# A change to a kernel

A Trainium2 kernel in raw Bass. Each change is traced through the code before it is run; then its result is given, and at the end why.

## The inputs

From the reference program:

~~~python
kernel_name = 'mk_decoder_postln_d1_seqx_r8_88cdb5'
~~~

The reference program's inputs, by name, type and shape:

~~~text
x: float32 [8, 256, 128]
ctx_1024: float32 [8, 512, 128]
L0_attn_ln_gamma: float32 [128]
L0_attn_ln_beta: float32 [128]
L0_attn_w_qkv: float32 [128, 3072]
L0_attn_w_out: float32 [1024, 128]
L0_attn_log_temp: float32 [1]
L0_xattn_Wq: float32 [128, 128]
L0_xattn_bq: float32 [128]
L0_xattn_Wk: float32 [128, 128]
L0_xattn_bk: float32 [128]
L0_xattn_Wv: float32 [128, 128]
L0_xattn_bv: float32 [128]
L0_xattn_ln_gamma: float32 [128]
L0_xattn_ln_beta: float32 [128]
L0_ffn_W1: float32 [512, 128]
L0_ffn_b1: float32 [512]
L0_ffn_W2: float32 [128, 512]
L0_ffn_b2: float32 [128]
~~~

## The kernel

This version passes the check below. Parts that the changes do not touch are left out, as marked.

~~~python
from contextlib import ExitStack
import numpy as np
import concourse.bass as bass
from concourse import mybir
F32, BF16 = mybir.dt.float32, mybir.dt.bfloat16
I16, U16, I32 = mybir.dt.int16, mybir.dt.uint16, mybir.dt.int32
ALU = mybir.AluOpType
ACT = mybir.ActivationFunctionType
AX = mybir.AxisListType
P = 128
B, N, D = 8, 256, 128
S = 512
HEADS, DH = 16, 64
INNER = HEADS * DH
TOK = B * N
TILES = TOK // P
OFFSET = 129.0
GROUPS = HEADS // 4
UNIT = 1024
BANK = 512
HID = 512
HC = HID // P
XHEADS = 16
XDH = D // XHEADS
EPS = 1e-5
TINY = 1e-8
STAGES = 4
KB = 512
FLOOR = -0.5 + 2.0 ** -16
GROW = float(np.nextafter(np.float32(127.25 / 127), np.float32(0)))
FINE = 2.0 ** 14
def head_of(g, pos):
    return 4 * g + 2 * (pos % 2) + pos // 2
def decoder_layer(nc, x, ctx_in, at_g, at_b, w_qkv, w_out, log_temp, x_wq, x_bq, x_wk, x_bk, x_wv,
# ... lines 35 to 37 left out
    with ctx:
        ctx.enter_context(nc.allow_non_contiguous_dma(reason="small vectors"))
        mem = ctx.enter_context(nc.sbuf_tensor("mem", [P, 200 * KB], BF16))
        def at(kb, shape, dt):
            n = int(np.prod(shape)) * (2 if dt in (F32, I32) else 1)
            start = int(kb * KB)
            v = mem[:, start:start + n]
            if dt != BF16:
                v = v.bitcast(dt)
            if len(shape) > 1:
                names = "abcd"[:len(shape)]
                v = v.rearrange(f"p ({' '.join(names)}) -> p {' '.join(names)}",
                                **{c: s for c, s in zip(names[1:], shape[1:])})
            return v
        def sb(name, shape, dt=F32):
            return ctx.enter_context(nc.sbuf_tensor(name, shape, dt))
        ps = ctx.enter_context(nc.psum_tensor("ps", [P, 8, BANK], F32))
        def sem(name):
            if name not in sems:
                sems[name] = ctx.enter_context(nc.semaphore(name))
            return sems[name]
# ... lines 59 to 75 left out
        w1_n = at(12, [HC, D], BF16)
        w2_n = at(13, [HID], BF16)
# ... lines 78 to 83 left out
        a1 = at(132, [B, D], F32)
        cs_T = at(136, [1, D], F32)[0:B]
        r2 = at(137, [1, D], F32)[0:B]
        bkv = at(138, [2, D], F32)[0:B]
        bv_sel = at(140, [B, D], F32)[0:B]
        bk_sel = at(144, [B, D], F32)[0:B]
        cs_sel = at(148, [B, B], F32)
        ctx_sum = at(150, [B, D], F32)
        xw_T = at(157.5, [2, D], F32)
# ... lines 93 to 115 left out
        def o_pair(bb, u):
            return o_fv[:, bb, u // 2, (u % 2) * UNIT:(u % 2 + 1) * UNIT]
# ... lines 118 to 141 left out
        ident_b = sb("ident_b", [P, P], BF16)
        ones_b = sb("ones_b", [3, P], BF16)
        w1T = sb("w1T", [P, HID], BF16)
        w2T = sb("w2T", [P, HC, D], BF16)
        fold1 = sb("fold1", [P, 8, P], I16)
        fold2 = fold1[:, :, 0:DH]
        diag = fold1[:].bitcast(F32).rearrange("p (k x) n -> p k (x n)", x=2)
# ... lines 149 to 185 left out
        def col(name):
            names.setdefault(name, len(names))
            assert len(names) <= 64
            return c[:, names[name]:names[name] + 1]
        block = ctx.enter_context(nc.Block())
        QKV_UNITS = 12
        QKV_MAX_DVE = (3, 7, 11)
        QKV_CODE_DVE = (2, 5, 8, 11)
        DOT_UNITS = 8
        DOT_MAX_DVE = (3, 7)
        QKV_MAX_RING = 4
        QKV_RING = 3
        DOT_RING = 4
        def rank(u, mine):
            return sum(1 for k in range(u + 1) if k in mine)
        def split(n, dve):
            return [u for u in range(n) if u not in dve], list(dve)
        @block.sync
        def _(sp):
# ... lines 205 to 212 left out
            def stage_group(phase, grp, slot):
                sp.wait_ge(sem(f"dots_{phase}_unit"), 2 * grp + 2)
                sp.dma_start(stage[:, slot], qk_g[:, grp]).then_inc(sem(f"staged_{phase}{slot}"), 16)
# ... lines 216 to 223 left out
            def transpose_group(grp, slot):
                sp.wait_ge(sem("fine"), 2 * grp + 6)
                sp.dma_start_transpose(
                    t_g[:, grp], fine_ring[:, slot].rearrange("p c n -> p (c n)").bitcast(BF16),
                ).then_inc(sem(f"transposed{slot}"), 16)
            sp.wait_ge(sem("xm_whole"), 1)
            sp.dma_start(m_dram, xm).then_inc(sem("xm_saved"), 16)
            sp.wait_ge(sem("dots_max_unit"), B * DOT_UNITS + 2 * STAGES)
            for s in range(STAGES):
                stage_group("codes", s, s)
# ... lines 234 to 241 left out
            def stage_v(b, h):
                sp.wait_ge(sem("av_group"), b * 4 + 12)
                sp.dma_start(v_stage[:, h], v_b[:, b]).then_inc(sem(f"v_staged{h}"), 16)
            for s in range(2):
                transpose_group(B * GROUPS - STAGES + s, s % 2)
            sp.wait_ge(sem("dots_codes_unit"), B * DOT_UNITS + 2 * STAGES)
            sp.dma_start(w_out_again, w_out.rearrange("(j p) d -> p j d", p=P)).then_inc(sem("w_out_again"), 16)
            sp.wait_ge(sem("exp_done"), B * DOT_UNITS + 4)
            for h in range(2):
                stage_v(h, h)
# ... lines 252 to 270 left out
        def _(pool):
            pl = nc.gpsimd
            count = [0]
            def link(ins):
                ins.then_inc(sem("pool_chain"), 1)
                count[0] += 1
                pool.wait_ge(sem("pool_chain"), count[0])
# ... lines 278 to 291 left out
            pl.memset(s512[:], float(S))
            pl.tensor_scalar(ident_b[:], ident[:], 1.0, 0.0, ALU.mult, ALU.add).then_inc(sem("consts"), 1)
            pl.memset(run_max, 0.0).then_inc(sem("run_max_zero"), 1)
            link(pl.memset(cs_sel, 0.0))
# ... lines 296 to 326 left out
            pl.tensor_tensor(xm, xm, ident[:].rearrange("p (o d) -> p o d", o=1).to_broadcast((P, B, D)),
                             ALU.add).then_inc(sem("xm_whole"), 1)
            pool.wait_ge(sem("xbv_ready"), 1)
            rest = xbv_col
            for k in range(3):
# ... lines 332 to 355 left out
            for slot in range(2):
                pool.wait_ge(sem(f"transposed{slot}"), 16 + 16 * B * GROUPS // 2)
            with pool.Fori(0, B // 2) as bb:
                for h in range(2):
# ... lines 360 to 367 left out
            def x1_beta(q):
                pool.wait_ge(sem("x1_part"), q + 1)
                pl.tensor_tensor(x1b[:, 4 * q:4 * q + 4], x1[:, 4 * q:4 * q + 4],
                                 gb_x[:, 1:2].to_broadcast((P, 4, D)), ALU.add).then_inc(sem("x1b_ready"), 1)
            def gamma_n2(q):
                pool.wait_ge(sem("n2_ready"), q + 1)
                pl.tensor_tensor(t1[:, 4 * q:4 * q + 4], t2[:, 4 * q:4 * q + 4],
                                 gb_x[:, 0:1].to_broadcast((P, 4, D)), ALU.mult).then_inc(sem("n2_scaled"), 1)
            def x2_b2(q):
                pool.wait_ge(sem("x2_ready"), q + 1)
                pl.tensor_tensor(x2b[:, 4 * q:4 * q + 4], x2[:, 4 * q:4 * q + 4],
                                 b2_b.to_broadcast((P, 4, D)), ALU.add).then_inc(sem("x2b_ready"), 1)
# ... lines 380 to 388 left out
        def _(pe):
            te = nc.tensor
            def mm(o_, l_, r_, start=True, stop=True):
                return te.matmul(o_, l_, r_, start=start, stop=stop)
            n_across = [0]
            def across(bank, src, n):
                n_across[0] += 1
                pe.wait_ge(sem("diagonals"), n_across[0])
                for k in range(0, n, 4):
                    m = min(4, n - k)
                    last = mm(ps[:, bank + k // 4, 0:m * P],
                              ones[:], src[:, k:k + m].rearrange("p k n -> p (k n)"))
                last.then_inc(sem("across"), 1)
            pe.wait_ge(sem("consts"), 1)
            across(7, diag6, 2)
# ... lines 404 to 417 left out
            last.then_inc(sem("gram_ps"), 1)
            pe.wait_ge(sem("xw_T"), 1)
            across(6, diag6[:, 2:6], 4)
            across(7, diag, 1)
            pe.wait_ge(sem("gram_ready"), 1)
            pe.wait_ge(sem("ctx_sum"), 1)
            for b in range(B):
                last = mm(ps[0:B, 4, 0:D], cs_sel[:, b], ctx_sum[:, b], b == 0, b == B - 1)
            last.then_inc(sem("cs_ps"), 1)
            pe.wait_ge(sem("cs_T"), 1)
            te.transpose(ps[:, 5, 0:B], cs_T[:, 0], ident[0:B, 0:B]).then_inc(sem("cs_T_ps"), 1)
            pe.wait_ge(sem("hT_ready"), 2)
            for half in range(2):
                mm(ps[:, half, :], cs_T[:, 0], bv_sel[:, 4 * half:4 * half + 4].rearrange("p b d -> p (b d)"),
                   True, False)
                for b in range(4 * half, 4 * half + 4):
                    last = mm(ps[:, half, (b % 4) * P:(b % 4 + 1) * P], gram[:, b], xw_T[:, 1], False, b % 4 == 3)
            last.then_inc(sem("a1_ps"), 1)
            pe.wait_ge(sem("cs_col"), 1)
            mm(ps[0:B, 4, 0:D], cs_col[:], xw_T[:, 1], True, False)
            mm(ps[0:B, 4, 0:D], s512[:], bkv[0:1, 1], False, True).then_inc(sem("r2_ps"), 1)
            w5 = w_codes.rearrange("p (s g j c) -> p s g j c", s=3, g=GROUPS, j=2)
            w_v = w_codes[:, 2 * INNER:3 * INNER]
            hT_t = hT_codes.rearrange("p (g k n) -> p g k n", g=GROUPS, k=4)
            def qkv_unit(gi, u, slot):
                for k in range(2):
                    if u < 8:
                        jj, kind, half = u // 4, (u // 2) % 2, u % 2
                        tok = half * UNIT + k * BANK
                        last = mm(ps[:, 2 * slot + k, :], w5[:, kind, gi, jj], hT_codes[:, tok:tok + BANK])
                    else:
                        last = mm(ps[:, 2 * slot + k, :], hT_t[:, gi, u - 8], w_v[:, k * BANK:(k + 1) * BANK])
                return last
            def free_slot(i, u, n, ring, dve, act_sem, dve_sem):
                acts, dves = split(n, dve)
                old = u - ring
                back = 1 if old < 0 else 0
                old %= n
                if old in dves:
                    pe.wait_ge(sem(dve_sem), (i + 1 - back) * len(dves) + rank(old, dves))
                else:
                    pe.wait_ge(sem(act_sem), (i + 1 - back) * len(acts) + rank(old, acts))
            pe.wait_ge(sem("a1_ready"), 1)
            pe.wait_ge(sem("r2_ready"), 1)
            pe.wait_ge(sem("w_codes"), 1)
            pe.wait_ge(sem("hT_codes"), 1)
            pe.wait_ge(sem("h_scale"), 1)
            with pe.Fori(0, GROUPS) as gi:
                for u in range(QKV_UNITS):
                    free_slot(gi, u, QKV_UNITS, QKV_MAX_RING, QKV_MAX_DVE, "qkv_max_act", "qkv_max_dve")
                    qkv_unit(gi, u, u % QKV_MAX_RING).then_inc(sem("qkv_max_unit"), 1)
            free_slot(GROUPS - 1, QKV_UNITS - 1 + QKV_MAX_RING, QKV_UNITS, QKV_MAX_RING, QKV_MAX_DVE,
                      "qkv_max_act", "qkv_max_dve")
            for half in range(2):
                mm(ps[:, 6 + half, :], xw_T[:, 0], a1[:, 4 * half:4 * half + 4].rearrange("p b d -> p (b d)"),
                   True, False)
                for b in range(4 * half, 4 * half + 4):
                    last = mm(ps[:, 6 + half, (b % 4) * P:(b % 4 + 1) * P], bk_sel[:, b], r2[:, 0],
                              False, b % 4 == 3)
            last.then_inc(sem("kv_ps"), 1)
            pe.sem_inc(sem("dots_max_unit"), 2 * STAGES)
            across(5, diag, 1)
            with pe.Fori(0, GROUPS) as gi:
                for u in range(QKV_UNITS):
                    free_slot(gi, u, QKV_UNITS, QKV_RING, QKV_CODE_DVE, "qkv_code_act", "qkv_code_dve")
                    qkv_unit(gi, u, u % QKV_RING).then_inc(sem("qkv_code_unit"), 1)
            pe.wait_ge(sem("kv_ready"), 2)
            pe.wait_ge(sem("xbq_loaded"), 16)
            for u in range(QKV_UNITS - 2, QKV_UNITS):
                free_slot(GROUPS - 1, u + QKV_RING, QKV_UNITS, QKV_RING, QKV_CODE_DVE,
                          "qkv_code_act", "qkv_code_dve")
            for half in range(2):
                rhs = kvm[:, 4 * half:4 * half + 4].rearrange("p b d -> p (b d)")
                mm(ps[:, 6 + half, :], xw_n[:, 0], rhs)
            for b in range(B):
                last = mm(ps[:, 5, b:b + 1], kvm[:, b], xbq_col[:])
            last.then_inc(sem("xm_ps"), 1)
            pe.wait_ge(sem("mlp_codes"), 1)
            b3 = ps[:, 3].bitcast(BF16).rearrange("p (k n) -> p k n", n=P)
            for k in range(HC):
                te.transpose(b3[:, k], w1_n[:, k], ident_b[:])
            for k in range(HC):
                last = te.transpose(b3[:, 4 + k], w2_n[:, k * P:(k + 1) * P], ident_b[:])
            last.then_inc(sem("mlp_T_ps"), 1)
            def dots_unit(u, slot):
                cq, st = u % 2, stage[:, u // 2]
                for pos in (0, 2, 1, 3):
                    part = slice(DH * (pos // 2), DH * (pos // 2) + DH)
                    last = mm(ps[:, 2 * slot + pos // 2, (pos % 2) * N:(pos % 2 + 1) * N],
                              st[part, pos % 2, cq * P:(cq + 1) * P], st[part, 2 + pos % 2, :])
                return last
            pe.wait_ge(sem("mlp_T"), 1)
            with pe.Fori(0, B) as b:
                for u in range(DOT_UNITS):
                    if u % 2 == 0:
                        pe.wait_ge(sem(f"staged_max{u // 2}"), b * 16 + 16)
                    free_slot(b, u, DOT_UNITS, DOT_RING, DOT_MAX_DVE, "dots_max_act", "dots_max_dve")
                    dots_unit(u, u % DOT_RING).then_inc(sem("dots_max_unit"), 1)
            pe.wait_ge(sem("xbv_parts"), 1)
            free_slot(B - 1, DOT_UNITS - 1 + DOT_RING, DOT_UNITS, DOT_RING, DOT_MAX_DVE,
                      "dots_max_act", "dots_max_dve")
            te.transpose(ps[0:3 * B, 6, 0:D], xbv_parts[:].rearrange("p k b -> p (k b)"), ident[:])\
                .then_inc(sem("xbv_T_ps"), 1)
            pe.sem_inc(sem("dots_codes_unit"), 2 * STAGES)
            pe.sem_inc(sem("av_group"), 16)
            pe.sem_inc(sem("y_ready_u"), 3)
            across(7, diag, 1)
            with pe.Fori(0, B) as b:
                for u in range(DOT_UNITS):
                    if u % 2 == 0:
                        pe.wait_ge(sem(f"staged_codes{u // 2}"), b * 16 + 16)
                    pe.wait_ge(sem("y_ready_u"), b * DOT_UNITS + u + 1)
                    dots_unit(u, u % DOT_RING).then_inc(sem("dots_codes_unit"), 1)
            across(0, diag, 1)
            pe.wait_ge(sem("attn_scale"), 1)
            with pe.Fori(0, B // 2) as bb:
                for h in range(2):
                    pe.wait_ge(sem("v_sum"), bb * 2 + h + 1)
                    for g in range(GROUPS):
                        slot = 2 * h + g // 2
                        if g % 2 == 0:
# ... lines 539 to 541 left out
                        for pj in range(2):
                            pair = 2 * g + pj
                            mm(ps[:, 2 * slot + g % 2, pj * N:(pj + 1) * N],
                               v_sum[:, h, pair * P:(pair + 1) * P], minus, True, False)
                            for odd in range(2):
                                pos = 2 * odd + pj
                                hd = head_of(g, pos)
                                for mc in range(2):
                                    last = mm(ps[DH * odd:DH * odd + DH, 2 * slot + g % 2, pj * N:(pj + 1) * N],
                                              v_stage[:, h, mc, hd * DH:(hd + 1) * DH],
                                              tc_[:, :, pos, mc, :], False, mc == 1)
                        last.then_inc(sem("av_group"), 1)
            across(0, diag, 1)
            pe.wait_ge(sem("o_scale"), 1)
            for b in range(B):
                pe.wait_ge(sem("o_codes_odd" if b % 2 else "o_codes"), b // 2 + 1)
                for cq in range(2):
                    t = 2 * b + cq
                    for j in range(8):
                        last = mm(ps[:, t // 4, (t % 4) * P:(t % 4 + 1) * P],
                                  o_codes[:, b, 2, j, cq * P:(cq + 1) * P], w_out_codes[:, j], j == 0, j == 7)
                if b % 2 == 1:
                    last.then_inc(sem("proj_bank"), 1)
            across(4, diag, 1)
            def transpose_x1(q):
                pe.wait_ge(sem("x1_part"), q + 1)
                for t in range(4 * q, 4 * q + 4):
                    last = te.transpose(ps[:, 4 + t // 4, (t % 4) * P:(t % 4 + 1) * P], x1[:, t], ident[:])
                last.then_inc(sem("x1T_ps"), 1)
            def cross_attention(q):
                pe.wait_ge(sem("x1T_ready"), q + 1)
                rows = xbv_again[:, 2 * q:2 * q + 2].rearrange("k b (o d) -> k b o d", o=1)
                mm(ps[:, q].rearrange("p (b o d) -> p b o d", b=2, o=2), ones_b[:],
                   rows.to_broadcast((3, 2, 2, D)), True, False)
                for t in range(4 * q, 4 * q + 4):
                    last = mm(ps[:, t // 4, (t % 4) * P:(t % 4 + 1) * P], x1T[:, t * P:(t + 1) * P],
                              xm_again[:, t // 2], False, t % 4 == 3)
                last.then_inc(sem("att_ps"), 1)
# ... lines 580 to 600 left out
            across(4, diag, 2)
            pe.wait_ge(sem("hid_codes"), HC)
            for t in range(TILES):
                for k in range(HC):
# ... lines 605 to 609 left out
        def _(act):
# ... lines 611 to 620 left out
            def sqrt_of(name):
                act.wait_ge(sem(name + "_var"), 1)
                sc.activation(sd[:], mv[:, :, 1], ACT.Sqrt, bias=col("eps"), scale=1.0)\
                    .then_inc(sem(name + "_sd"), 1)
# ... lines 625 to 631 left out
            act.wait_ge(sem("xw_T_ps"), 1)
            sc.activation(xw_T.rearrange("p k n -> p (k n)"), ps[:, 6, 0:2 * P], ACT.Copy).then_inc(sem("xw_T"), 1)
            act.wait_ge(sem("gram_ps"), 1)
            sc.activation(gram.rearrange("p b d -> p (b d)"), ps[:, 4:6].rearrange("p a n -> p (a n)"),
                          ACT.Copy).then_inc(sem("gram_ready"), 1)
            act.wait_ge(sem("w_scale"), 1)
            sc.activation(w_qkv_i, w_qkv_f, ACT.Copy, scale=i4[:, 2:3]).then_inc(sem("w_qkv_i"), 1)
            act.wait_ge(sem("cs_ps"), 1)
            sc.activation(cs_T[:, 0], ps[0:B, 4, 0:D], ACT.Copy).then_inc(sem("cs_T"), 1)
            act.wait_ge(sem("cs_T_ps"), 1)
            sc.activation(cs_col[:], ps[:, 5, 0:B], ACT.Copy).then_inc(sem("cs_col"), 1)
            act.wait_ge(sem("a1_ps"), 1)
            sc.activation(a1.rearrange("p b d -> p (b d)"), ps[:, 0:2].rearrange("p a n -> p (a n)"),
                          ACT.Copy).then_inc(sem("a1_ready"), 1)
            act.wait_ge(sem("r2_ps"), 1)
            sc.activation(r2[:, 0], ps[0:B, 4, 0:D], ACT.Copy).then_inc(sem("r2_ready"), 1)
            def max_units(phase, n, iters, dve, ring, scale):
                acts, _ = split(n, dve)
                act.sem_inc(sem(f"{phase}_max_act"), len(acts))
                prime = 2 * STAGES if phase == "dots" else 0
                with act.Fori(0, iters) as i:
                    for k, u in enumerate(acts):
                        act.wait_ge(sem(f"{phase}_max_unit"), i * n + u + 1 + prime)
                        act.wait_ge(sem(f"{phase}_folded"), i * len(acts) + k + 1)
                        s = 2 * (u % ring)
                        sc.activation(abs_t[:, k % 3], ps[:, s:s + 2].rearrange("p a n -> p (a n)"),
                                      ACT.Abs, scale=scale).then_inc(sem(f"{phase}_max_act"), 1)
            max_units("qkv", QKV_UNITS, GROUPS, QKV_MAX_DVE, QKV_MAX_RING, GROW)
            acts, _ = split(QKV_UNITS, QKV_CODE_DVE)
            act.sem_inc(sem("qkv_code_act"), len(acts))
            act.wait_ge(sem("qkv_scale"), 1)
            with act.Fori(0, GROUPS) as gi:
                for k, u in enumerate(acts):
                    act.wait_ge(sem("qkv_code_unit"), gi * QKV_UNITS + u + 1)
                    act.wait_ge(sem("cast_a"), gi * len(acts) + k + 1)
                    s = 2 * (u % QKV_RING)
                    sc.activation(code_i[:, k % 4], ps[:, s:s + 2].rearrange("p a n -> p (a n)"), ACT.Identity,
                                  scale=col("g_qkv"), bias=col("floor")).then_inc(sem("qkv_code_act"), 1)
            act.wait_ge(sem("xm_ps"), 1)
            sc.activation(xm.rearrange("p b d -> p (b d)"), ps[:, 6:8].rearrange("p a n -> p (a n)"),
                          ACT.Copy).then_inc(sem("xm_ready"), 1)
            sc.activation(xbv_col[:], ps[:, 5, 0:B], ACT.Copy).then_inc(sem("xbv_ready"), 1)
            act.wait_ge(sem("mlp_T_ps"), 1)
            b3 = ps[:, 3].bitcast(BF16)
            sc.activation(w1T[:], b3[:, 0:HID], ACT.Copy)
            sc.activation(w2T[:].rearrange("p k n -> p (k n)"), b3[:, HID:2 * HID], ACT.Copy)\
                .then_inc(sem("mlp_T"), 1)
            act.wait_ge(sem("dots_grow"), 1)
            max_units("dots", DOT_UNITS, B, DOT_MAX_DVE, DOT_RING, col("temp_grow"))
            act.wait_ge(sem("xbv_T_ps"), 1)
            sc.activation(xbv_rows, ps[0:3 * B, 6, 0:D], ACT.Copy).then_inc(sem("xbv_rows"), 1)
            sc.activation(col("warm"), col("eps"), ACT.Exp)
            act.wait_ge(sem("dots_scale"), 1)
            act.sem_inc(sem("exp_done"), 4)
            scale_reg = act.alloc_register("s_dots_bits")
            act.reg_load(scale_reg, col("s_dots")[0:1].bitcast(I32))
            with act.Fori(0, B) as b:
                for u in range(DOT_UNITS):
                    unit = b * DOT_UNITS + u
                    if u % 2 == 0:
                        act.wait_ge(sem("neg_max"), b * 4 + u // 2 + 1)
                    act.wait_ge(sem("fine"), unit + 1)
                    for pos in range(4):
                        ins = sc.activation(e_ring[:, u % 4, pos], y_ring[:, u % 4, pos], ACT.Exp,
                                            scale=scale_reg, bias=neg_max[:, u % 4, pos:pos + 1],
                                            accum_out=row_sum[:, u % 4, pos:pos + 1])
                    ins.then_inc(sem("exp_done"), 1)
            act.sem_inc(sem("o_abs"), 4)
            with act.Fori(0, B // 2) as bb:
                for u in range(4):
                    act.wait_ge(sem("av_group"), bb * 8 + 2 * u + 18)
                    src = ps[:, 2 * u:2 * u + 2].rearrange("p a n -> p (a n)")
                    sc.activation(o_pair(bb, u), src, ACT.Copy)
                    act.wait_ge(sem("o_folded"), bb * 4 + u + 1)
                    sc.activation(abs_o[:, u], src, ACT.Abs, scale=GROW).then_inc(sem("o_abs"), 1)
# ... lines 707 to 715 left out
            def sqrt_part(name, q):
                act.wait_ge(sem(name + "_var"), q + 1)
                sc.activation(sd[:, 4 * q:4 * q + 4], mv[:, 4 * q:4 * q + 4, 1], ACT.Sqrt, bias=col("eps"),
                              scale=1.0).then_inc(sem(name + "_sd"), 1)
            def x1T_part(q):
                act.wait_ge(sem("x1T_ps"), q + 1)
                sc.activation(x1T[:, q * BANK:(q + 1) * BANK], ps[:, 4 + q, :], ACT.Copy).then_inc(sem("x1T_ready"), 1)
            def norm2(q):
                act.wait_ge(sem("ln2_shift"), q + 1)
                for t in range(4 * q, 4 * q + 4):
                    ins = sc.activation(t2[:, t], ps[:, t // 4, (t % 4) * P:(t % 4 + 1) * P], ACT.Identity,
                                        scale=rsd[:, t:t + 1], bias=nmr[:, t:t + 1])
                ins.then_inc(sem("n2_ready"), 1)
            def sqrt1(q):
                sqrt_part("ln1", q)
            def sqrt2(q):
                sqrt_part("ln2", q)
            def sqrt3(q):
                sqrt_part("ln3", q)
# ... lines 735 to 741 left out
            b67 = ps[:, 6:8].rearrange("p a n -> p (a n)").bitcast(BF16)
            sc.activation(x2T[:, UNIT:], b67[:, UNIT:], ACT.Copy).then_inc(sem("x2T_ready"), 1)
            act.wait_ge(sem("b1_loaded"), 16)
            for hc in range(HC):
# ... lines 746 to 751 left out
            for hc in (1, 3):
                sc.activation(hid_i[:, hc], hid[:, hc], ACT.Copy, scale=col("inv")).then_inc(sem("hid_i_act"), 1)
            for q in range(4):
                sqrt_part("ln4", q)
        @block.vector
        def _(dve):
            ve = nc.vector
            count = [0]
            def link(ins):
                ins.then_inc(sem("dve_chain"), 1)
                count[0] += 1
                dve.wait_ge(sem("dve_chain"), count[0])
            def ts(o_, i_, s1, s2, op0, op1=None):
                if op1 is None:
                    return ve.tensor_scalar(o_, i_, s1, None, op0)
                return ve.tensor_scalar(o_, i_, s1, s2, op0, op1)
            def absmax(o_, i_):
                return ve.tensor_reduce(o_, i_, AX.X, ALU.max, apply_absolute_value=True)
            def across(vals, n, dg, bank, res):
                across_send(vals, n, dg)
                across_take(n, bank, res)
            n_taken = [0]
            def across_send(vals, n, dg):
                for k in range(n):
                    ins = ts(dg[:, k], ident[:], vals[:, k:k + 1], None, ALU.mult)
                ins.then_inc(sem("diagonals"), 1)
            def across_take(n, bank, res):
                n_taken[0] += 1
                dve.wait_ge(sem("across"), n_taken[0])
                for k in range(0, n, 4):
                    m = min(4, n - k)
                    ins = ve.tensor_reduce(res[:, k:k + m],
                                           ps[:, bank + k // 4, 0:m * P].rearrange("p (k n) -> p k n", n=P),
                                           AX.X, ALU.max)
                link(ins)
            def scale_of(grown, n, s_out, inv_out, factor=1.0):
                t_, ti, tu = cb[:, 0:n], cb[:, 0:n].bitcast(I16), cb[:, 0:n].bitcast(U16)
                link(ts(t_, grown, factor, TINY * GROW, ALU.mult, ALU.max))
                link(ts(ti, tu, float(1 - 6 * 128), None, ALU.add))
                link(ts(ti, ti, 0x7F80, None, ALU.bitwise_and))
                link(ts(cb[:, 8:8 + n].bitcast(I16), ti, -1.0, float(0x7F00), ALU.mult, ALU.add))
                ve.tensor_copy(s_out, t_)
                link(ve.tensor_copy(inv_out, cb[:, 8:8 + n]))
            def norm_stats(src, name):
                for t in range(TILES):
                    ins = ve.bn_stats(stats[:, t], src[:, t])
                link(ins)
                for t in range(TILES):
                    ins = ve.bn_aggr(mv[:, t], stats[:, t])
                ins.then_inc(sem(name + "_var"), 1)
                dve.wait_ge(sem(name + "_sd"), 1)
                link(ve.reciprocal(rsd[:], sd[:]))
            def norm(dst, src, t):
                return ts(dst[:, t], src[:, t], mv[:, t, 0:1], rsd[:, t:t + 1], ALU.subtract, ALU.mult)
# ... lines 806 to 863 left out
            link(ts(w2_i, w2_f, i2w[:, 1:2], None, ALU.mult))
            ve.tensor_copy(w1_n, w1_i)
            ve.tensor_copy(w2_n, w2_i).then_inc(sem("mlp_codes"), 1)
            dve.wait_ge(sem("temp_raw"), 1)
            link(ts(col("t4096"), col("temp_raw"), 4096.0, None, ALU.mult))
# ... lines 869 to 875 left out
            EARLY = 1
            def max_pass(phase, n, iters, dve_units, ring):
                acts, dves = split(n, dve_units)
                dve.sem_inc(sem(f"{phase}_max_dve"), len(dves))
                dve.sem_inc(sem(f"{phase}_folded"), 3)
                prime = 2 * STAGES if phase == "dots" else 0
                order = list(range(n))
                for u in dves:
                    order.remove(u)
                    order.insert(u - EARLY, u)
                with dve.Fori(0, iters) as i:
                    for u in order:
                        s = 2 * (u % ring)
                        if u in dves:
                            k = dves.index(u)
                            dve.wait_ge(sem(f"{phase}_max_unit"), i * n + u + 1 + prime)
                            absmax(d_max[:, bass.ds(i * len(dves) + k, 1)],
                                   ps[:, s:s + 2].rearrange("p a n -> p (a n)")).then_inc(sem(f"{phase}_max_dve"), 1)
                        else:
                            k = acts.index(u)
                            dve.wait_ge(sem(f"{phase}_max_act"), (i + 1) * len(acts) + k + 1)
                            dve.wait_ge(sem(f"{phase}_folded"), i * len(acts) + k + 1)
                            ve.tensor_tensor(run_max[:, k % 3], run_max[:, k % 3], abs_t[:, k % 3], ALU.max)\
                                .then_inc(sem(f"{phase}_folded"), 1)
                dve.wait_ge(sem(f"{phase}_folded"), iters * len(acts) + 3)
                dve.wait_ge(sem(f"{phase}_max_dve"), (iters + 1) * len(dves))
            def whole_max(phase, runs, n_d, factor):
                for k in range(1, runs.shape[1]):
                    link(ve.tensor_tensor(runs[:, 0], runs[:, 0], runs[:, k], ALU.max))
                link(ve.tensor_reduce(col("m"), runs[:, 0], AX.X, ALU.max))
                if n_d:
                    link(ve.tensor_reduce(col("md"), d_max[:, 0:n_d], AX.X, ALU.max))
                    link(ts(cb[:, 0:1], col("md"), factor, None, ALU.mult))
                    link(ts(col("m"), cb[:, 0:1], col("m"), None, ALU.max))
            dve.wait_ge(sem("run_max_zero"), 1)
            max_pass("qkv", QKV_UNITS, GROUPS, QKV_MAX_DVE, QKV_MAX_RING)
            whole_max("qkv", run_max, 3 * GROUPS, GROW)
            across(col("m"), 1, diag, 5, col("x"))
            scale_of(col("x"), 1, col("s_qkv"), col("i_qkv"), factor=col("s_hw"))
            ts(col("g_qkv"), col("s_hw"), col("i_qkv"), None, ALU.mult).then_inc(sem("qkv_scale"), 1)
            link(ts(col("s_qq"), col("s_qkv"), col("s_qkv"), None, ALU.mult))
            dve.wait_ge(sem("qkv_scale"), 1)
            dve.wait_ge(sem("kv_ps"), 1)
            for half in range(2):
                ve.tensor_tensor(kvm[:, 4 * half:4 * half + 4],
                                 ps[:, 6 + half].rearrange("p (b d) -> p b d", d=D),
                                 mask.rearrange("p (o d) -> p o d", o=1).to_broadcast((P, 4, D)),
                                 ALU.mult).then_inc(sem("kv_ready"), 1)
            acts, dves = split(QKV_UNITS, QKV_CODE_DVE)
            dve.sem_inc(sem("qkv_code_dve"), len(dves))
            dve.sem_inc(sem("cast_a"), 4)
            qk_h = qk.rearrange("p (f b) g s n -> p f b g s n", f=2)
            v_g = v_codes.rearrange("p (g k) n -> p g k n", k=4)
            def cast_unit(gi, u):
                if u in dves:
                    k = dves.index(u)
                    dve.wait_ge(sem("qkv_code_dve"), (gi + 1) * len(dves) + k + 1)
                    src = code_i[:, 4 + k]
                else:
                    k = acts.index(u)
                    dve.wait_ge(sem("qkv_code_act"), (gi + 1) * len(acts) + k + 1)
                    src = code_i[:, k % 4]
                if u < 8:
                    jj, kind, half = u // 4, (u // 2) % 2, u % 2
# ... lines 940 to 944 left out
                else:
                    ins.then_inc(sem("cast_v"), 1)
            with dve.Fori(0, GROUPS) as gi:
                for u in range(QKV_UNITS):
                    if u in dves:
                        dve.wait_ge(sem("qkv_code_unit"), gi * QKV_UNITS + u + 1)
                        s = 2 * (u % QKV_RING)
                        ts(code_i[:, 4 + dves.index(u)], ps[:, s:s + 2].rearrange("p a n -> p (a n)"),
                           col("g_qkv"), FLOOR, ALU.mult, ALU.add).then_inc(sem("qkv_code_dve"), 1)
                    if u:
                        cast_unit(gi, u - 1)
                cast_unit(gi, QKV_UNITS - 1)
            dve.wait_ge(sem("run_max_zero"), 2)
            max_pass("dots", DOT_UNITS, B, DOT_MAX_DVE, DOT_RING)
            whole_max("dots", run_max, len(DOT_MAX_DVE) * B, col("temp_grow"))
            across(col("m"), 1, diag, 7, col("x"))
            scale_of(col("x"), 1, col("s_dots"), col("i_dots"), factor=col("s_qq"))
            link(ts(col("g_dots"), col("s_qq"), col("temp"), col("i_dots"), ALU.mult, ALU.mult))
            ts(col("ns_dots"), col("s_dots"), -1.0, None, ALU.mult).then_inc(sem("dots_scale"), 1)
            dve.wait_ge(sem("dots_scale"), 1)
            dve.wait_ge(sem("xbv_rows"), 1)
            dve.sem_inc(sem("y_ready_u"), 1)
            for slot in range(2):
                dve.sem_inc(sem(f"transposed{slot}"), 16)
            def codes(unit, k):
                dve.wait_ge(sem("dots_codes_unit"), unit + 2 * STAGES + 1)
                dve.wait_ge(sem("exp_done"), unit + 1)
                ts(y_ring[:, k].rearrange("p h n -> p (h n)"),
                   ps[:, 2 * k:2 * k + 2].rearrange("p a n -> p (a n)"),
                   col("g_dots"), FLOOR, ALU.mult, ALU.add).then_inc(sem("y_ready_u"), 1)
            def row_reciprocals(unit, k):
                dve.wait_ge(sem("exp_done"), unit + 5)
                dve.wait_ge(sem("r_fine"), unit + 1)
                ve.reciprocal(row_inv[:, k], row_sum[:, k]).then_inc(sem("row_inv"), 1)
            def fold_reciprocals(grp, half):
                dve.wait_ge(sem("row_inv"), 2 * grp + 2)
                dve.wait_ge(sem("r_folded"), grp + 1)
                ve.tensor_tensor(r_run[:], r_run[:], row_inv[:, 2 * half:2 * half + 2], ALU.max)\
                    .then_inc(sem("r_folded"), 1)
            def step(grp, half, new, old):
                y = y_ring[:, 2 * half:2 * half + 2].rearrange("p u h n -> p (u h) n")
                dve.wait_ge(sem("y_ready_u"), 2 * grp + 6)
                ve.tensor_tensor(fold1[:], y[:, :, 0:P], y[:, :, P:N], ALU.max).then_inc(sem("fold1"), 1)
                fold_reciprocals(grp, half)
# ... lines 989 to 997 left out
                for k in range(2):
                    if new:
                        codes(2 * grp + 2 + k, 2 * (1 - half) + k)
                    if old and k == 1:
                        row_reciprocals(2 * grp - 1, 2 * (1 - half) + 1)
            groups = B * GROUPS
            ve.memset(r_run[:], 0.0)
            ve.memset(row_inv[:], 0.0).then_inc(sem("row_inv"), 4)
            dve.wait_ge(sem("row_inv"), 4)
            dve.sem_inc(sem("r_folded"), 1)
            codes(0, 0)
            codes(1, 1)
# ... lines 1010 to 1031 left out
            for slot in range(2):
                dve.wait_ge(sem(f"transposed{slot}"), 16 + 16 * B * GROUPS // 2)
            link(ve.memset(minus, -OFFSET))
            dve.sem_inc(sem("o_folded"), 1)
            def fold_o(nth, k):
                dve.wait_ge(sem("o_abs"), nth + 2)
                dve.wait_ge(sem("o_folded"), nth + 1)
                ve.tensor_tensor(run_o[:, 0], run_o[:, 0], abs_o[:, k], ALU.max).then_inc(sem("o_folded"), 1)
# ... lines 1040 to 1074 left out
            def quarter(q):
                return slice(4 * q, 4 * q + 4)
            def tile_stats(q, src, done):
                for t in range(4 * q, 4 * q + 4):
                    ins = ve.bn_stats(stats[:, t], src(t))
                ins.then_inc(sem(done), 1)
            def moments(name, q, stats_done):
                dve.wait_ge(sem(stats_done), q + 1)
                for t in range(4 * q, 4 * q + 4):
                    ins = ve.bn_aggr(mv[:, t], stats[:, t])
                ins.then_inc(sem(name + "_var"), 1)
            def factor(name, q):
                dve.wait_ge(sem(name + "_sd"), q + 1)
                ve.reciprocal(rsd[:, quarter(q)], sd[:, quarter(q)]).then_inc(sem(name + "_rsd"), 1)
            def normalise(name, dst, src, q, done):
                dve.wait_ge(sem(name + "_rsd"), q + 1)
                for t in range(4 * q, 4 * q + 4):
                    ins = norm(dst, src, t)
                ins.then_inc(sem(done), 1)
            def residual(q):
                dve.wait_ge(sem("p_i"), q + 1)
                ve.scalar_tensor_tensor(xr[:, quarter(q)], p_i[:, quarter(q)], col("s_proj"),
                                        x_again[:, quarter(q)], ALU.mult, ALU.add).then_inc(sem("xr"), 1)
            def stats1(q):
                dve.wait_ge(sem("xr"), q + 1)
                tile_stats(q, lambda t: xr[:, t], "ln1_stats")
            def moments1(q):
                moments("ln1", q, "ln1_stats")
            def factor1(q):
                factor("ln1", q)
            def norm1(q):
                normalise("ln1", x1, xr, q, "x1_part")
            def stats2(q):
                dve.wait_ge(sem("att_ps"), q + 1)
                tile_stats(q, lambda t: ps[:, t // 4, (t % 4) * P:(t % 4 + 1) * P], "ln2_stats")
            def moments2(q):
                moments("ln2", q, "ln2_stats")
            def factor2(q):
                factor("ln2", q)
            def shift2(q):
                dve.wait_ge(sem("ln2_rsd"), q + 1)
                ve.scalar_tensor_tensor(nmr[:, quarter(q)], mv[:, quarter(q), 0], -1.0, rsd[:, quarter(q)],
                                        ALU.mult, ALU.mult).then_inc(sem("ln2_shift"), 1)
            def sum3(q):
                dve.wait_ge(sem("n2_scaled"), q + 1)
                dve.wait_ge(sem("x1b_ready"), q + 1)
                ve.tensor_tensor(t3[:, quarter(q)], t1[:, quarter(q)], x1b[:, quarter(q)], ALU.add)\
                    .then_inc(sem("t3"), 1)
            def stats3(q):
                dve.wait_ge(sem("t3"), q + 1)
                tile_stats(q, lambda t: t3[:, t], "ln3_stats")
            def moments3(q):
                moments("ln3", q, "ln3_stats")
            def factor3(q):
                factor("ln3", q)
            def norm3(q):
                normalise("ln3", x2, t3, q, "x2_ready")
            def extremes(q):
                dve.wait_ge(sem("x2_ready"), q + 1)
                x2f = x2[:, quarter(q)].rearrange("p t d -> p (t d)")
                ve.tensor_reduce(m8[:, 0, q:q + 1], x2f, AX.X, ALU.max)
                ve.tensor_reduce(m8[:, 1, q:q + 1], x2f, AX.X, ALU.min, negate=True).then_inc(sem("x2_m"), 1)
# ... lines 1137 to 1149 left out
            def affine(name, src_max, bank, s_out):
                across(src_max, 2, diag, bank, x2c[:])
                link(ve.tensor_tensor(col("range"), x2c[:, 0:1], x2c[:, 1:2], ALU.add))
                link(ts(s_out, col("range"), 1.0 / 255, TINY, ALU.mult, ALU.max))
                ve.reciprocal(col("inv"), s_out).then_inc(sem(name + "_inv"), 1)
                dve.wait_ge(sem(name + "_inv"), 1)
                link(ts(gb_i[:, 0:1], x2c[:, 1:2], col("inv"), None, ALU.mult))
                link(ts(col("zp"), gb_i[:, 0:1], -128.0, -128.0, ALU.add, ALU.max))
                link(ts(col("zp"), col("zp"), 127.0, None, ALU.min))
                ts(col("lo"), col("zp"), -1.0, -128.0, ALU.mult, ALU.add)
                link(ts(col("hi"), col("zp"), -1.0, 127.0, ALU.mult, ALU.add))
# ... lines 1161 to 1183 left out
            def output(q):
                dve.wait_ge(sem("x2b_ready"), q + 1)
                dve.wait_ge(sem("mlp_ps"), q + 1)
                ve.scalar_tensor_tensor(xr[:, quarter(q)], ps[:, q].rearrange("p (t d) -> p t d", d=D),
                                        col("s_hw2"), x2b[:, quarter(q)], ALU.mult, ALU.add).then_inc(sem("y_sum"), 1)
            def stats4(q):
                dve.wait_ge(sem("y_sum"), q + 1)
                tile_stats(q, lambda t: xr[:, t], "ln4_stats")
            def moments4(q):
                moments("ln4", q, "ln4_stats")
            def factor4(q):
                factor("ln4", q)
            def norm4(q):
                normalise("ln4", y_out, xr, q, "y_ready")
# ... lines 1198 to 1203 left out
_INS = ["x", "ctx_1024", "L0_attn_ln_gamma", "L0_attn_ln_beta", "L0_attn_w_qkv", "L0_attn_w_out",
# ... lines 1205 to 1207 left out
def kernel(**inputs):
# ... lines 1209 to 1212 left out
    for name in _INS:
        a = np.ascontiguousarray(inputs[name])
        arrays[f"in_{name}"] = a
        args.append(nc.dram_tensor(f"in_{name}", a.shape, mybir.dt.from_np(a.dtype), kind="ExternalInput").ap())
    out = nc.dram_tensor("out_0", (B, N, D), F32, kind="ExternalOutput").ap()
    m_dram = nc.dram_tensor("xattn_matrix", (P, B, D), F32).ap()
    bv_dram = nc.dram_tensor("xattn_row", (3 * B, D), BF16).ap()
# ... lines 1220 to 1223 left out
~~~

## The check

Each version is built for the chip and then run in the instruction-level simulator with its race detector on. The run must end, and the outputs must be finite and agree with the reference within bounds. A version can fail by a data race, a semaphore race, a deadlock, NaN or inf, wrong values, a read of memory that it has not written, or a refusal by the build. The simulator fills memory that was never written with NaN and refuses most reads of bytes that still belong to an earlier tile.

## Change 1, to the kernel above

~~~diff
--- before.py
+++ after.py
@@ -466,17 +466,17 @@
                 for u in range(QKV_UNITS):
                     free_slot(gi, u, QKV_UNITS, QKV_MAX_RING, QKV_MAX_DVE, "qkv_max_act", "qkv_max_dve")
                     qkv_unit(gi, u, u % QKV_MAX_RING).then_inc(sem("qkv_max_unit"), 1)
-            free_slot(GROUPS - 1, QKV_UNITS - 1 + QKV_MAX_RING, QKV_UNITS, QKV_MAX_RING, QKV_MAX_DVE,
+            free_slot(GROUPS - 1, QKV_UNITS - 2 + QKV_MAX_RING, QKV_UNITS, QKV_MAX_RING, QKV_MAX_DVE,
                       "qkv_max_act", "qkv_max_dve")
             for half in range(2):
-                mm(ps[:, 6 + half, :], xw_T[:, 0], a1[:, 4 * half:4 * half + 4].rearrange("p b d -> p (b d)"),
+                mm(ps[:, 4 + half, :], xw_T[:, 0], a1[:, 4 * half:4 * half + 4].rearrange("p b d -> p (b d)"),
                    True, False)
                 for b in range(4 * half, 4 * half + 4):
-                    last = mm(ps[:, 6 + half, (b % 4) * P:(b % 4 + 1) * P], bk_sel[:, b], r2[:, 0],
+                    last = mm(ps[:, 4 + half, (b % 4) * P:(b % 4 + 1) * P], bk_sel[:, b], r2[:, 0],
                               False, b % 4 == 3)
             last.then_inc(sem("kv_ps"), 1)
             pe.sem_inc(sem("dots_max_unit"), 2 * STAGES)
-            across(5, diag, 1)
+            across(7, diag, 1)
             with pe.Fori(0, GROUPS) as gi:
                 for u in range(QKV_UNITS):
                     free_slot(gi, u, QKV_UNITS, QKV_RING, QKV_CODE_DVE, "qkv_code_act", "qkv_code_dve")
@@ -492,13 +492,6 @@
             for b in range(B):
                 last = mm(ps[:, 5, b:b + 1], kvm[:, b], xbq_col[:])
             last.then_inc(sem("xm_ps"), 1)
-            pe.wait_ge(sem("mlp_codes"), 1)
-            b3 = ps[:, 3].bitcast(BF16).rearrange("p (k n) -> p k n", n=P)
-            for k in range(HC):
-                te.transpose(b3[:, k], w1_n[:, k], ident_b[:])
-            for k in range(HC):
-                last = te.transpose(b3[:, 4 + k], w2_n[:, k * P:(k + 1) * P], ident_b[:])
-            last.then_inc(sem("mlp_T_ps"), 1)
             def dots_unit(u, slot):
                 cq, st = u % 2, stage[:, u // 2]
                 for pos in (0, 2, 1, 3):
@@ -506,21 +499,28 @@
                     last = mm(ps[:, 2 * slot + pos // 2, (pos % 2) * N:(pos % 2 + 1) * N],
                               st[part, pos % 2, cq * P:(cq + 1) * P], st[part, 2 + pos % 2, :])
                 return last
-            pe.wait_ge(sem("mlp_T"), 1)
+            pe.wait_ge(sem("xbv_ready"), 1)
             with pe.Fori(0, B) as b:
                 for u in range(DOT_UNITS):
                     if u % 2 == 0:
                         pe.wait_ge(sem(f"staged_max{u // 2}"), b * 16 + 16)
                     free_slot(b, u, DOT_UNITS, DOT_RING, DOT_MAX_DVE, "dots_max_act", "dots_max_dve")
                     dots_unit(u, u % DOT_RING).then_inc(sem("dots_max_unit"), 1)
+            for u in (DOT_UNITS - 2, DOT_UNITS - 1):
+                free_slot(B - 1, u + DOT_RING, DOT_UNITS, DOT_RING, DOT_MAX_DVE, "dots_max_act", "dots_max_dve")
+            pe.wait_ge(sem("mlp_codes"), 1)
+            b5 = ps[:, 5].bitcast(BF16).rearrange("p (k n) -> p k n", n=P)
+            for k in range(HC):
+                te.transpose(b5[:, k], w1_n[:, k], ident_b[:])
+            for k in range(HC):
+                last = te.transpose(b5[:, 4 + k], w2_n[:, k * P:(k + 1) * P], ident_b[:])
+            last.then_inc(sem("mlp_T_ps"), 1)
             pe.wait_ge(sem("xbv_parts"), 1)
-            free_slot(B - 1, DOT_UNITS - 1 + DOT_RING, DOT_UNITS, DOT_RING, DOT_MAX_DVE,
-                      "dots_max_act", "dots_max_dve")
             te.transpose(ps[0:3 * B, 6, 0:D], xbv_parts[:].rearrange("p k b -> p (k b)"), ident[:])\
                 .then_inc(sem("xbv_T_ps"), 1)
             pe.sem_inc(sem("dots_codes_unit"), 2 * STAGES)
             pe.sem_inc(sem("av_group"), 16)
-            pe.sem_inc(sem("y_ready_u"), 3)
+            pe.sem_inc(sem("y_ready_u"), 2)
             across(7, diag, 1)
             with pe.Fori(0, B) as b:
                 for u in range(DOT_UNITS):
@@ -671,13 +671,13 @@
             sc.activation(xm.rearrange("p b d -> p (b d)"), ps[:, 6:8].rearrange("p a n -> p (a n)"),
                           ACT.Copy).then_inc(sem("xm_ready"), 1)
             sc.activation(xbv_col[:], ps[:, 5, 0:B], ACT.Copy).then_inc(sem("xbv_ready"), 1)
-            act.wait_ge(sem("mlp_T_ps"), 1)
-            b3 = ps[:, 3].bitcast(BF16)
-            sc.activation(w1T[:], b3[:, 0:HID], ACT.Copy)
-            sc.activation(w2T[:].rearrange("p k n -> p (k n)"), b3[:, HID:2 * HID], ACT.Copy)\
-                .then_inc(sem("mlp_T"), 1)
             act.wait_ge(sem("dots_grow"), 1)
             max_units("dots", DOT_UNITS, B, DOT_MAX_DVE, DOT_RING, col("temp_grow"))
+            act.wait_ge(sem("mlp_T_ps"), 1)
+            b5 = ps[:, 5].bitcast(BF16)
+            sc.activation(w1T[:], b5[:, 0:HID], ACT.Copy)
+            sc.activation(w2T[:].rearrange("p k n -> p (k n)"), b5[:, HID:2 * HID], ACT.Copy)\
+                .then_inc(sem("mlp_T"), 1)
             act.wait_ge(sem("xbv_T_ps"), 1)
             sc.activation(xbv_rows, ps[0:3 * B, 6, 0:D], ACT.Copy).then_inc(sem("xbv_rows"), 1)
             sc.activation(col("warm"), col("eps"), ACT.Exp)
@@ -910,7 +910,7 @@
             dve.wait_ge(sem("run_max_zero"), 1)
             max_pass("qkv", QKV_UNITS, GROUPS, QKV_MAX_DVE, QKV_MAX_RING)
             whole_max("qkv", run_max, 3 * GROUPS, GROW)
-            across(col("m"), 1, diag, 5, col("x"))
+            across(col("m"), 1, diag, 7, col("x"))
             scale_of(col("x"), 1, col("s_qkv"), col("i_qkv"), factor=col("s_hw"))
             ts(col("g_qkv"), col("s_hw"), col("i_qkv"), None, ALU.mult).then_inc(sem("qkv_scale"), 1)
             link(ts(col("s_qq"), col("s_qkv"), col("s_qkv"), None, ALU.mult))
@@ -918,9 +918,10 @@
             dve.wait_ge(sem("kv_ps"), 1)
             for half in range(2):
                 ve.tensor_tensor(kvm[:, 4 * half:4 * half + 4],
-                                 ps[:, 6 + half].rearrange("p (b d) -> p b d", d=D),
+                                 ps[:, 4 + half].rearrange("p (b d) -> p b d", d=D),
                                  mask.rearrange("p (o d) -> p o d", o=1).to_broadcast((P, 4, D)),
                                  ALU.mult).then_inc(sem("kv_ready"), 1)
+            dve.wait_ge(sem("kv_ready"), 2)
             acts, dves = split(QKV_UNITS, QKV_CODE_DVE)
             dve.sem_inc(sem("qkv_code_dve"), len(dves))
             dve.sem_inc(sem("cast_a"), 4)
@@ -962,8 +963,9 @@
             link(ts(col("g_dots"), col("s_qq"), col("temp"), col("i_dots"), ALU.mult, ALU.mult))
             ts(col("ns_dots"), col("s_dots"), -1.0, None, ALU.mult).then_inc(sem("dots_scale"), 1)
             dve.wait_ge(sem("dots_scale"), 1)
+            dve.wait_ge(sem("mlp_T"), 1)
             dve.wait_ge(sem("xbv_rows"), 1)
-            dve.sem_inc(sem("y_ready_u"), 1)
+            dve.sem_inc(sem("y_ready_u"), 2)
             for slot in range(2):
                 dve.sem_inc(sem(f"transposed{slot}"), 16)
             def codes(unit, k):
~~~

### Trace

1. The hunks, in order.
 - PE after the QKV max loop: the `free_slot` unit becomes `QKV_UNITS - 2 + QKV_MAX_RING`. The kv matmuls move from banks 6,7 to 4,5, and `across` moves from bank 5 to 7.
 - PE before dots: the MLP transposes through bank 3 and the `mlp_T` wait go.
 - PE: `wait_ge(sem("xbv_ready"), 1)` stands before the dots max loop. After it come two `free_slot` calls and the MLP transposes into bank 5. PE's `y_ready_u` priming drops from 3 to 2.
 - ACT: the `w1T`/`w2T` copies move behind `max_units("dots")` and read bank 5.
 - DVE: `across` reads bank 7, `kvm` reads banks 4,5, and a `kv_ready` 2 wait is added.
 - DVE: an `mlp_T` wait is added, and its `y_ready_u` priming rises from 1 to 2.

2. Does the new `free_slot` protect banks 4,5? With u=14, ring 4, `old` is 10 and `back` is 0. Unit 10 is not in (3,7,11), so the wait is `qkv_max_act` >= (3+1)*9 + 9 = 45. ACT gives 9 by `sem_inc` and 4*9 = 36 by activations, which makes 45. Slot 2 is used by units 2, 6 and 10, all ACT units. Every ACT read of banks 0-5 has therefore completed before the kv matmul writes. Closed by the full count.

3. Unit 11 (slot 3, banks 6,7) is no longer awaited by PE. Who touches bank 7 next? `across(7, diag, 1)` waits on `diagonals`. DVE sends that only after `dve.wait_ge(sem(f"{phase}_max_dve"), (iters + 1) * len(dves))`, which is 15. All `absmax` reads of banks 6,7 are done by then. ACT never reads slot 3 in this phase. Closed.

4. Is kv data in banks 4,5 overwritten by the code loop? The ring is 3, so u=0 and u=1 write banks 0-3 and u=2 writes banks 4,5. For gi=0, u=2, `old` = -1 mod 12 = 11, which is in (2,5,8,11). The wait is `qkv_code_dve` >= 0*4 + 4. The only supply of the first 4 is `dve.sem_inc(sem("qkv_code_dve"), len(dves))`. That now follows `dve.wait_ge(sem("kv_ready"), 2)`, and both `kvm` multiplies have completed at 2. A DVE sequencer increment could otherwise overtake the reads, and the added wait prevents that. In a middle trip, gi=2, u=2 waits for 2*4+4 = 12, the last code unit of gi=1. The count is regular.

5. Could that form a cycle? DVE needs `kv_ps` and `across`. PE issues both before its code loop, and units 0 and 1 need nothing from this point. DVE then releases unit 2. No cycle.

6. Accumulation in banks 4,5: the first matmul of each half has start True over all 512 columns, and the four following add 128 columns each with start False. Only one group is open per bank, so the zero-region rule of the Trainium skill's PSUM page is kept. DVE multiplies one PSUM input with an SBUF mask, which is legal.

7. Bank 7 before the xm matmuls: DVE's `across_take` is linked before `kvm` is written, and PE waits for `kv_ready` 2 before writing banks 6,7. Bank 5 for the xbv column is covered by the `free_slot` calls for units 10 and 11 (11 being slot 2). Closed.

8. Dots max now starts on `xbv_ready`. Which reads were covered by the removed `mlp_T` wait? ACT reads banks 6,7 into `xm`, then bank 5 into `xbv_col`, whose completion raises `xbv_ready`. The PSUM page calls the ScalarE queue strict FIFO, so the xm read precedes that completion. Banks 0-3 were read by code units through 10, already awaited by PE. Bank 3 no longer holds transposes. Closed.

9. The transposes after the dots loop. For u=6: `old`=6, an ACT unit, and the wait is 8*6+6 = 54 = 6+48. For u=7: `old`=7, a DVE unit, and the wait is 8*2+2 = 18 = 2+16. All readers of the eight banks have finished. Eight 128-column bf16 blocks fill 1024 bf16 elements, exactly 2 KiB in bank 5, with even runs. ACT slices 0:512 and 512:1024. The xbv transpose goes to bank 6, separate from bank 5 and after the same waits.

10. Does the move deadlock ACT or PE? ACT finishes all dots max units before waiting on `mlp_T_ps`. PE needs only the finished dots max units, ACT's and DVE's, and `mlp_codes`, which DVE raised before its QKV max pass. The visible chain has no cycle. A left-out line that waits on `mlp_T` cannot be judged.

11. `w1_n` at 12 KiB and `w2_n` at 13 KiB (1024 bytes each) must now survive dots max. Visible writers then: ACT writes `abs_t`, DVE writes `run_max` and `d_max`, Pool adds `ident` into `xm`, SP stages into `stage`. `abs_t`, `run_max` and `d_max` were already written in the QKV phase after `w1_n` was produced, and the passing order read the weights later still. The addresses of `stage` and `xm` are left out. `y_ring` writes come after the new `mlp_T` wait on DVE. No printed overwriter.

12. The `y_ready_u` change: PE 2 plus DVE 2 gives 4 as before. Units 0 and 1 wait for 1 and 2 and write banks 0-3. Unit 2 waits for 3 and writes banks 4,5. Unit 3 waits for 4 and writes banks 6,7. Value 3 needs DVE's increment, since `codes` follows it on the same queue. DVE first waits for `mlp_T` (bank 5 read), `xbv_rows` (bank 6 read) and the across result (bank 7 read). With 3 on PE, unit 2 could have overwritten bank 5 unread; with 2 it cannot. Unit 4 waits for 5, after `codes(0, 0)`. `step` waits for 2*0+6 = 6, which is 4 plus two codes, unchanged.

13. Does PE's later MLP use of `w1T` still have order? PE has no direct `mlp_T` wait, but ACT raises it, DVE waits, DVE increments `y_ready_u`, and PE needs that for unit 2. The chain is complete and precedes the MLP.

14. Forecast: no printed access is left unordered and every count closes. The riskiest new access is unit 2 of the codes loop writing bank 5 over the transposes; `dve.wait_ge(sem("mlp_T"), 1)` with the 2+2 priming closes it. The residue is the hidden arena addresses and hidden waits on `mlp_T`. A pass is expected.

Verdict before the run: it passes the check (chance of passing: 85 in 100).

### Result

The version passed the check.

## Why change 1 passed

A near version failed with a data race:

~~~text
PsumBankConflict: PSUM bank conflict (core 0): PE WRITE(ps) and the earlier DVE READ(ps) both use PSUM bank 4, partitions 0-31, and nothing orders them: the earlier instruction is DVE instruction #179 and engine PE is only synchronized with DVE instructions through #178.
Prior Instruction I-2427 : DVE TensorTensor wait:S[kv_ps]>=1 out=[dt.float32@mem_set:[[51200, 128], [1, 512]]] in=[dt.float32@ps_set+2048:[[4096, 128], [1, 512]], dt.float32@mem_set+40832:[[51200, 128], [0, 4], [1, 128]]] op=AluOpType.mult  update:S[kv_ready]++1
[cut]
~~~

From that version to this one:

~~~diff
--- before.py
+++ after.py
@@ -507,4 +507,6 @@
                     free_slot(b, u, DOT_UNITS, DOT_RING, DOT_MAX_DVE, "dots_max_act", "dots_max_dve")
                     dots_unit(u, u % DOT_RING).then_inc(sem("dots_max_unit"), 1)
+            for u in (DOT_UNITS - 2, DOT_UNITS - 1):
+                free_slot(B - 1, u + DOT_RING, DOT_UNITS, DOT_RING, DOT_MAX_DVE, "dots_max_act", "dots_max_dve")
             pe.wait_ge(sem("mlp_codes"), 1)
             b5 = ps[:, 5].bitcast(BF16).rearrange("p (k n) -> p k n", n=P)
@@ -515,6 +517,4 @@
             last.then_inc(sem("mlp_T_ps"), 1)
             pe.wait_ge(sem("xbv_parts"), 1)
-            free_slot(B - 1, DOT_UNITS - 1 + DOT_RING, DOT_UNITS, DOT_RING, DOT_MAX_DVE,
-                      "dots_max_act", "dots_max_dve")
             te.transpose(ps[0:3 * B, 6, 0:D], xbv_parts[:].rearrange("p k b -> p (k b)"), ident[:])\
                 .then_inc(sem("xbv_T_ps"), 1)
@@ -922,4 +922,5 @@
                                  mask.rearrange("p (o d) -> p o d", o=1).to_broadcast((P, 4, D)),
                                  ALU.mult).then_inc(sem("kv_ready"), 1)
+            dve.wait_ge(sem("kv_ready"), 2)
             acts, dves = split(QKV_UNITS, QKV_CODE_DVE)
             dve.sem_inc(sem("qkv_code_dve"), len(dves))
~~~

The easiest place to break is banks 4,5. The change puts the kv product there, and QKV code unit 2 (slot 2 of `QKV_RING = 3`) writes the same banks. In gi=0 that unit's `free_slot` waits for `qkv_code_dve` >= 4, and only `dve.sem_inc(sem("qkv_code_dve"), len(dves))` supplies that count.

The rule is from the Trainium skill's PSUM page: a sequencer-only increment waits for earlier instructions to be dispatched, not completed. Such an increment therefore says nothing about the two `kvm` multiplies before it. The added `dve.wait_ge(sem("kv_ready"), 2)` holds it back, because each multiply raises `kv_ready` on completion.

The near version lacks that line. It also lacks the two `free_slot` calls before the MLP transposes, but those transposes write bank 5, and the message is about bank 4. Its message names I-2427, a DVE TensorTensor that waits on `kv_ps`, reads `ps_set+2048` (bank 4, since 4 × 512 = 2048) and updates `kv_ready`. PE is synchronized through #178 while this read is #179. The PE instruction is cut from the message; it is likely code unit 2.

In the kernel before the change the kv product lay in banks 6,7, outside the code ring's banks 0-5. The next PE write there, the xm matmuls, followed `pe.wait_ge(sem("kv_ready"), 2)`.

The trace in hindsight. The forecast was right. Step 4 decided it: wait value 4, one source, and the increment held behind `kv_ready` 2, with the remark that a DVE sequencer increment "could otherwise overtake the reads". The near version's message fits that: it reports such a read in bank 4 with nothing ordering a PE write after it, though it does not name the increment.

The recounts agree: 45, 15, 4 and 12, 54 and 18, and 2 + 2 = 4.

Step 10 (hidden waits on `mlp_T`) and step 11 (hidden addresses of `stage` and `xm`) rested partly on left-out lines. The pass settles both for the simulator only; a chip was not run.

To carry over. When a change moves a PSUM result into banks that a later ring reuses, find the increment that first frees that ring slot. If it is a sequencer-only priming increment, check that a wait on the readers' completion semaphore or an explicit drain of the reading engine stands before it, or that the writer itself waits for the readers, as PE does here with `pe.wait_ge(sem("xbv_ready"), 1)`.
